# A change to a kernel

A Trainium2 kernel in Tile. Each change is traced through the code before it is run; then its result is given, and at the end why.

## The reference

~~~python
import numpy as np
import jax
import jax.numpy as jnp
def _softmax(x, axis=-1):
    return jax.nn.softmax(x, axis=axis)
def _gelu(x):
    return jax.nn.gelu(x, approximate=True)
def _silu(x):
    return jax.nn.silu(x)
def _sigmoid(x):
    return jax.nn.sigmoid(x)
def _layernorm(x, axis=-1, eps=1e-5):
    m = jnp.mean(x, axis=axis, keepdims=True)
    v = jnp.var(x, axis=axis, keepdims=True)
    return (x - m) / jnp.sqrt(v + eps)
def _scatter_add(tgt, idx, src, axis=0):
    return tgt.at[idx].add(src)
def _segment_sum(src, seg, n):
    return jax.ops.segment_sum(src, seg, n)
kernel_name = 'mk_adj_resnorm_d4_adj_512_45ee3c'
def setup_inputs(seed: int = 0):
    np.random.seed(seed)
    _w = jnp.asarray
    def _rec_inputs():
        import jax
        import jax.numpy as jnp
        _gk = jax.random.key(seed)
        x = 4.136e-05 + 0.9999 * jax.random.normal(jax.random.fold_in(_gk, 1), (2708, 512), jnp.float32)
        _a = jax.random.bernoulli(jax.random.fold_in(_gk, 2), 0.00295421, (2708, 2708))
        _a = jnp.logical_or(_a, jnp.swapaxes(_a, -1, -2))
        _af = _a.astype(jnp.float32)
        adj = _af
        return x, adj
    x, adj = _rec_inputs()
    def _L0_gnn_setup():
        import jax, jax.numpy as jnp
        import numpy as np
        N = 16384
        D_IN = 512
        D_OUT = 512
        AVG_DEG = 32.0
        key = jax.random.key(seed)
        k1, k2, k3, k4 = jax.random.split(key, 4)
        p = AVG_DEG / N
        adjacency = (jax.random.uniform(k1, (N, N)) < p).astype(jnp.float32)
        adjacency = jnp.maximum(adjacency, adjacency.T)
        node_degree = jnp.sum(adjacency, axis=1, keepdims=True) + 1.0
        x = jax.random.normal(k2, (N, D_IN), dtype=jnp.float32)
        W = jax.random.normal(k3, (D_IN, D_OUT), dtype=jnp.float32) * (1.0 / np.sqrt(D_IN))
        b = jax.random.normal(k4, (D_OUT,), dtype=jnp.float32) * 0.01
        return {'x': x, 'adjacency': adjacency, 'node_degree': node_degree, 'W': W, 'b': b}
    _L0_gnn_all = _L0_gnn_setup()
    _L0_gnn_in = {k: v for k, v in _L0_gnn_all.items() if k in ('W', 'b', )}
    del _L0_gnn_all
    def _L1_gnn_setup():
        import jax, jax.numpy as jnp
        import numpy as np
        EPS = 1e-08
        key = jax.random.key(seed)
        k1, k2, k3, k4 = jax.random.split(key, 4)
        N, IN, OUT = (8192, 512, 512)
        x = jax.random.normal(k1, (N, IN), dtype=jnp.float32)
        adj = jax.random.uniform(k2, (N, N), dtype=jnp.float32)
        W = jax.random.normal(k3, (OUT, IN), dtype=jnp.float32) * (1.0 / np.sqrt(IN))
        b = jax.random.normal(k4, (OUT,), dtype=jnp.float32) * 0.01
        return {'x': x, 'adj': adj, 'W': W, 'b': b}
    _L1_gnn_all = _L1_gnn_setup()
    _L1_gnn_in = {k: v for k, v in _L1_gnn_all.items() if k in ('W', 'b', )}
    del _L1_gnn_all
    def _L2_gnn_setup():
        import jax, jax.numpy as jnp
        import numpy as np
        N = 8192
        D = 512
        L = 2
        NEG_SLOPE = 0.01
        def _gat_layer(x, W, adj):
            proj = x @ W
            Wh, Ws = jnp.split(proj, 2, axis=-1)
            scores = Wh @ Ws.T
            a = jax.nn.softmax(scores, axis=-1) * adj
            out = a @ Wh
            out = out + x
            return jax.nn.leaky_relu(out, NEG_SLOPE)
        key = jax.random.key(seed)
        k1, k2, k3 = jax.random.split(key, 3)
        inputs = jax.random.normal(k1, (N, D), dtype=jnp.float32)
        adj = jax.random.randint(k2, (N, N), 0, 2).astype(jnp.float32)
        W_stack = jax.random.normal(k3, (L, D, 2 * D), dtype=jnp.float32) * (1.0 / np.sqrt(D))
        return {'inputs': inputs, 'adj': adj, 'W_stack': W_stack}
    _L2_gnn_all = _L2_gnn_setup()
    _L2_gnn_in = {k: v for k, v in _L2_gnn_all.items() if k in ('W_stack', )}
    del _L2_gnn_all
    def _L3_gnn_setup():
        import jax, jax.numpy as jnp
        import numpy as np
        N = 8192
        D_IN = 512
        HEADS = 8
        DPH = 512 // HEADS
        EDGE_P = 0.01
        key = jax.random.key(seed)
        k1, k2, k3 = jax.random.split(key, 3)
        H = jax.random.normal(k1, (N, D_IN), dtype=jnp.float32)
        adj = (jax.random.uniform(k2, (N, N)) < EDGE_P).astype(jnp.float32)
        limit = float(np.sqrt(6.0 / (D_IN + DPH)))
        W = jax.random.uniform(k3, (HEADS, D_IN, DPH), jnp.float32, -limit, limit)
        b = jnp.zeros((HEADS, DPH), jnp.float32)
        return {'H': H, 'adj': adj, 'W': W, 'b': b}
    _L3_gnn_all = _L3_gnn_setup()
    _L3_gnn_in = {k: v for k, v in _L3_gnn_all.items() if k in ('W', 'b', )}
    del _L3_gnn_all
    return {
        "x": x,
        "adj": adj,
        "L0_gnn_W": _L0_gnn_in["W"],
        "L0_gnn_b": _L0_gnn_in["b"],
        "L1_gnn_W": _L1_gnn_in["W"],
        "L1_gnn_b": _L1_gnn_in["b"],
        "L2_gnn_W_stack": _L2_gnn_in["W_stack"],
        "L3_gnn_W": _L3_gnn_in["W"],
        "L3_gnn_b": _L3_gnn_in["b"],
    }
def reference(x, adj, L0_gnn_W, L0_gnn_b, L1_gnn_W, L1_gnn_b, L2_gnn_W_stack, L3_gnn_W, L3_gnn_b):
    import jax
    import jax.numpy as jnp
    def _L0_gnn_ref(x, adjacency, node_degree, W, b):
        import jax, jax.numpy as jnp
        import numpy as np
        N = 16384
        D_IN = 512
        D_OUT = 512
        AVG_DEG = 32.0
        n = adjacency.shape[0]
        a_hat = adjacency + jnp.eye(n, dtype=adjacency.dtype)
        dinv = jax.lax.rsqrt(node_degree)
        a_norm = dinv * a_hat * dinv
        pooled = a_norm @ x + x
        return jax.nn.relu(pooled @ W + b)
    def _L1_gnn_ref(x, adj, W, b):
        import jax, jax.numpy as jnp
        import numpy as np
        EPS = 1e-08
        deg = adj.sum(axis=1)
        dis = (deg + EPS) ** (-0.5)
        a_norm = dis[:, None] * adj * dis[None, :]
        h = a_norm @ x
        return h @ W.T + b
    def _L2_gnn_ref(inputs, adj, W_stack):
        import jax, jax.numpy as jnp
        import numpy as np
        N = 8192
        D = 512
        L = 2
        NEG_SLOPE = 0.01
        def _gat_layer(x, W, adj):
            proj = x @ W
            Wh, Ws = jnp.split(proj, 2, axis=-1)
            scores = Wh @ Ws.T
            a = jax.nn.softmax(scores, axis=-1) * adj
            out = a @ Wh
            out = out + x
            return jax.nn.leaky_relu(out, NEG_SLOPE)
        x = inputs
        for l in range(W_stack.shape[0]):
            x = _gat_layer(x, W_stack[l], adj)
        return x
    def _L3_gnn_ref(H, adj, W, b):
        import jax, jax.numpy as jnp
        import numpy as np
        N = 8192
        D_IN = 512
        HEADS = 8
        DPH = 512 // HEADS
        EDGE_P = 0.01
        H_ = jnp.einsum('nd,hde->hne', H, W)
        out = jnp.einsum('nm,hme->hne', adj, H_) + b[:, None, :]
        return jnp.transpose(out, (1, 0, 2)).reshape(H.shape[0], HEADS * DPH)
    deg = jnp.maximum((adj != 0).astype(jnp.float32).sum(-1), 1.0)
    x = _layernorm(x + _L0_gnn_ref(x, adj, deg[..., None], L0_gnn_W, L0_gnn_b), axis=-1)
    x = _layernorm(x + _L1_gnn_ref(x, adj, L1_gnn_W, L1_gnn_b), axis=-1)
    x = _layernorm(x + _L2_gnn_ref(x, adj, L2_gnn_W_stack), axis=-1)
    x = _layernorm(x + _L3_gnn_ref(x, adj, L3_gnn_W, L3_gnn_b), axis=-1)
    return x
~~~

## The kernel

This version passes the check below. Parts that the changes do not touch are left out, as marked.

~~~python
from contextlib import ExitStack
import concourse.bass as bass
import concourse.tile as tile
from concourse import mybir
from concourse.masks import make_identity
from concourse._compat import with_exitstack
FP = mybir.dt.float32
FR = mybir.dt.float32r
BF = mybir.dt.bfloat16
I32 = mybir.dt.int32
U8 = mybir.dt.uint8
AF = mybir.ActivationFunctionType
# ... lines 13 to 16 left out
P = 128
N = 2708
D = 512
NB = 22
NP = NB * P
DC = D // P
BANK = 512
CH = [(0, 512), (512, 512), (1024, 512), (1536, 512), (2048, 384), (2432, 276)]
GROUPS = [(0, 4), (4, 8), (8, 12), (12, 16), (16, 19), (19, 22)]
GW = 256
NG = NP // GW
SW = 452
SCHUNKS = [(c, min(SW, N - c)) for c in range(0, N, SW)]
QUARTERS, QW = 4, P // 4
ONLY, REST = 2, 4
# ... lines 32 to 38 stand in the diff
def rows_of(i):
    return min(P, N - i * P)
class Ordered:
# ... lines 42 to 65 left out
class Kernel:
    def __init__(self, ctx, tc, x_in, x_t, adj, adj_t, w0, b0, w1, b1, w2, w2_t, w3, b3, out):
# ... lines 68 to 73 left out
        const = ctx.enter_context(tc.tile_pool(name="const", bufs=1))
        self.small = ctx.enter_context(tc.tile_pool(name="small", bufs=4))
        scratch = ctx.enter_context(tc.tile_pool(name="scratch", bufs=1, space=DRAM))
        tile_ = lambda name, shape, dt: const.tile(shape, dt, tag=name, name=name)
        self.ident = tile_("ident", [P, P], FP)
        self.ones = tile_("ones", [P, P], FP)
        self.ones_b = tile_("ones_b", [P, P], BF)
        self.rdeg = tile_("rdeg", [P, NB], FP)
        self.dis = tile_("dis", [P, NB], FP)
        self.nbad = len(CH) * NB
        self.bad = tile_("bad", [P, self.nbad + NB], FP)
# ... lines 85 to 92 stand in the diff
        self.saved = [
            [scratch.tile([P, D], FP, tag=f"x{s}_{i}", name=f"x{s}_{i}") for i in range(NB)]
            for s in range(3)
# ... lines 96 to 99 left out
        self.masks = [
            scratch.tile([P, NB, w], U8, tag=f"mask{k}", name=f"mask{k}")
            for k, (_, w) in enumerate(CH)
        ]
        self.turned = [
            [
                scratch.tile([P, DC, w], FP, tag=f"t{s}_{k}", name=f"t{s}_{k}")
                for k, (_, w) in enumerate(CH)
# ... lines 108 to 110 left out
    def constants(self, page):
# ... lines 112 to 114 left out
        nc.gpsimd.memset(self.ones_b, 1.0)
        nc.gpsimd.memset(self.feeds, 0.0)
        for q in range(QUARTERS):
# ... lines 118 to 132 stand in the diff
            out=self.since,
            in_=self.since,
            pattern=[[-1, P]],
# ... lines 136 to 140 left out
    def load_w(self, pool, src, width, name, bufs=1):
        w = pool.tile([P, DC, width], FP, tag="w", name=name, bufs=bufs)
        self.nc.gpsimd.dma_start(w, src.rearrange("(c p) f -> p c f", p=P))
        return w
    def rsqrt(self, dst, src, eps, nc=None):
        nc = nc or self.nc
        p, n = dst.shape
# ... lines 148 to 156 left out
        nc.vector.tensor_mul(dst, y, t)
    def layernorm(self, dst, r, nc=None):
# ... lines 159 to 168 left out
        ps = pool.tile([P, DC, P], FP, tag="tr", name=f"tr_{name}")
# ... lines 170 to 173 left out
        ps = pool.tile([P, D], FP, tag="mm", name=f"mm_{name}")
# ... lines 175 to 179 left out
    def attention(self, before, after):
        nc, tc, small = self.nc, self.tc, self.small
        with ExitStack() as ctx:
# ... lines 183 to 186 left out
            rows, turned, wpool = pool("rows", 4), pool("turned", 3), pool("wpool", 1)
# ... lines 188 to 193 left out
            wst = gat.tile([P, DC, N], FP, tag="wst", name="wst")
# ... lines 195 to 197 left out
            def scores(i):
# ... lines 199 to 203 left out
                for k, (c0, cw) in enumerate(SCHUNKS):
                    sp = ps_mm.tile([P, D], FP, tag="mm", name=f"sp{i}_{k}")
# ... lines 206 to 236 left out
            def weigh(i):
                s = smat[i % 2]
                acc = ps_acc.tile([P, D], FP, tag="acc", name=f"acc2_{i}")
                groups = [list(range(c, min(c + 4, NB))) for c in range(0, NB, 4)]
                def turn_group(k):
                    ps = ps_tr.tile([P, 4, P], FP, tag="tr", name=f"etr{i}_{k}")
                    et = etp.tile([P, 4, P], FP, tag="et", name=f"et{i}_{k}")
                    n = len(groups[k])
                    for q, c in enumerate(groups[k]):
                        nc.tensor.transpose(ps[:, q, :], s[:, bass.ts(c, P)], self.ident)
                    if k % 2:
                        nc.vector.tensor_copy(et[:, :n, :], ps[:, :n, :])
                    else:
                        nc.scalar.copy(et[:, :n, :], ps[:, :n, :])
                    return et
                et = turn_group(0)
                for k, group in enumerate(groups):
                    ahead = turn_group(k + 1) if k + 1 < len(groups) else None
                    for q, c in enumerate(group):
                        nc.tensor.matmul(
                            acc, et[:, q, :], z[c], start=(c == 0), stop=(c == NB - 1)
                        )
                    et = ahead
                return acc
            def finish(i, acc, rden, last):
                r = rows.tile([P, D], FP, tag="row", name=f"r2_{i}")
# ... lines 263 to 266 left out
                first = rows.tile([P, D], FP, tag="before", name=f"xb{i}", bufs=2)
# ... lines 268 to 272 left out
            for layer in range(2):
                w = self.load_w(wpool, self.w2[layer], 2 * D, f"w_2{layer}")
                for i in range(NB):
                    ps = self.transposed(ps_tr, x[i], f"x{i}")
                    xt = turned.tile([P, DC, P], FP, tag="t", name=f"xt{i}")
                    nc.scalar.copy(xt, ps)
                    ws = rows.tile([P, D], FP, tag="row", name=f"ws{i}")
# ... lines 280 to 293 left out
    def general(self):
        nc, tc, small = self.nc, self.tc, self.small
        ones, ones_b, rdeg, dis = self.ones[:, 0:1], self.ones_b[:, 0:1], self.rdeg, self.dis
        def layer(number, source, weights, scale, bias, epilogue):
            with ExitStack() as ctx:
# ... lines 299 to 302 left out
                rows, turned = pool("g_rows", 4), pool("g_turned", 3)
# ... lines 304 to 312 left out
                for i in range(NB):
                    xt = turned.tile([P, DC, P], FP, tag="t", name=f"g_xt{i}")
# ... lines 315 to 320 left out
                def count(g, at):
                    some = ap.tile([P, NB, GW], BF, tag="some", name=f"some{g}", bufs=1)
                    part = ap.tile([P, GW], FP, tag="part", name=f"part{g}")
# ... lines 324 to 330 left out
                            ps = ps_mm.tile([P, 2], FP, tag="mm", name=f"deg{i}")
# ... lines 332 to 368 left out
                        r = rows.tile([P, D], FP, tag="row", name=f"g_r{number}_{i}")
# ... lines 370 to 394 left out
    def other_weights(self):
        nc = self.nc
        with self.tc.tile_pool(name="ps_bad", bufs=1, space=PSUM) as ps_bad:
            total = self.small.tile([P, 1], FP, tag="bad_sum", name="bad_sum")
# ... lines 399 to 405 left out
    c0, cw = CH[k]
# ... lines 407 to 412 left out
def cost(columns):
    return 4 * columns / 2400
class Layer:
    def __init__(self, number, source, weights, bias):
        self.number, self.source, self.weights, self.bias = number, source, weights, bias
        self.hi, self.lo = [None] * NB, [None] * NB
        self.rows = [None] * NB
        self.acc, self.ht, self.done, self.part = {}, {}, {}, {}
# ... lines 421 to 424 left out
        self.layers, self.before, self.phase = layers, None, 0
        self.seq = [
            (ly, k, g) for ly in layers for k in range(len(CH)) for g in range(len(GROUPS))
        ]
class Fast:
    def __init__(self, kernel):
        self.k, self.tc = kernel, kernel.tc
        self.nc = Ordered(kernel.tc)
    def page(self, name, dtype=FP, shape=(P, BANK)):
        return self.pages.tile(list(shape), dtype, tag="page", name=name)
    def wide(self, name, shape=(P, D + P)):
        return self.wides.tile(list(shape), FP, tag="wide", name=name)
    def bank(self, half, name, shape=(P, BANK)):
        return self.banks[half % 2].tile(list(shape), FP, tag="bank", name=name)
    def run(self):
        kernel, nc = self.k, self.nc
        with ExitStack() as ctx:
            pool = lambda name, bufs, **kw: ctx.enter_context(
                self.tc.tile_pool(name=name, bufs=bufs, reuse_waits="tile", **kw)
            )
            self.pages, self.wides = pool("pages", PAGES), pool("wides", WIDES)
            self.small, self.lists = pool("small_f", 4), pool("lists", 1)
            self.banks = [pool(f"banks{h}", 4, space=PSUM) for h in range(2)]
            given = [kernel.x_in[bass.ts(i, P), :] for i in range(NB)]
            l0 = Layer(0, given, kernel.w0, kernel.b0)
            l1 = Layer(1, kernel.saved[0], kernel.w1, kernel.b1)
            l3 = Layer(3, kernel.saved[2], kernel.w3, kernel.b3)
            self.attention = attention = Attention(self)
            self.jobs, self.due, self.other = [], None, 1
            run = Run(l0, l1)
            for t in range(len(run.seq)):
                self.step(run, t)
# ... lines 457 to 467 stand in the diff
                l3.rows[j] = attention.made[j]
            self.prepare(*run.seq[8])
            for t in range(8, len(run.seq)):
                self.step(run, t)
            ly, k = run.before
            for i, n, ps in self.project(ly, k):
                self.finish(ly, k, [(i, n, self.combine(ly, i, n, ps))])
    def work(self, engine):
        while self.jobs:
            if self.due is None:
                self.due = next(self.jobs[0])
            if self.due != engine:
                return
            self.due = next(self.jobs[0], None)
            if self.due is not None:
                return
            self.jobs.pop(0)
    def early(self, run):
        seq = run.seq
        self.load(*seq[0])
        self.load(*seq[1])
        yield True
        self.prepare(*seq[0])
        for t in range(8):
            ly, k, g = seq[t]
            self.load(*seq[t + 2])
            if t == 4:
                self.load_weights(ly)
            if t < 7:
                self.prepare(*seq[t + 1])
            for j in range(*GROUPS[g]):
                self.multiply(ly, k, g, [j])
                self.attention.advance(2 * cost(CH[k][1]))
                yield True
            if g == 3:
                ly.begun[k] = [self.page(f"begun{k}_{d}") for d in range(DC)]
                for d, t in enumerate(ly.begun[k]):
                    (self.nc.vector.tensor_copy if d % 2 else self.nc.scalar.copy)(
                        t[:, : CH[k][1]], ly.acc[k][d][:, : CH[k][1]]
                    )
    def layernorm(self, rows):
        nc, small = self.nc, self.small
        m = len(rows)
        mv = small.tile([P, DC, 2], FP, tag="mv", name="mv")
        if any(n < P for _, _, n in rows):
            nc.vector.memset(mv, 1.0)
        for q, (r, _, n) in enumerate(rows):
# ... lines 515 to 517 left out
        y = small.tile([P, DC], FP, tag="y", name="y")[:, :m]
        self.rsqrt(y, mv[:, :m, 1], LN_EPS)
        for q, (r, o, n) in enumerate(rows):
# ... lines 521 to 526 stand in the diff
        y = small.tile([P, DC], FP, tag="rs_y", name="rs_y")[:p, :n]
        t = small.tile([P, DC], FP, tag="rs_t", name="rs_t")[:p, :n]
        v = small.tile([P, DC], FP, tag="rs_v", name="rs_v")[:p, :n]
# ... lines 530 to 535 left out
        nc.vector.tensor_mul(dst, y, t)
    def turn(self, rows, k, half, name, dst, queue):
        nc, cw = self.nc, CH[k][1]
        for c in range(DC):
            ps = self.bank(half, f"tr_{name}_{c}")
            for q, (r, n) in enumerate(rows):
# ... lines 542 to 546 left out
            queue.dma_start(dst[:, c, :], t[:, :cw])
    def load_weights(self, ly):
        nc = self.nc
        ly.w = []
# ... lines 551 to 554 left out
        ly.bt = self.page(f"bias{ly.number}")
# ... lines 556 to 560 left out
    def halve(self, ly, j):
        nc = self.nc
        hi = self.page(f"xh{ly.number}_{j}", FR)
        lo = self.page(f"xl{ly.number}_{j}", FR)
# ... lines 565 to 568 left out
        ly.hi[j], ly.lo[j], ly.rows[j] = hi, lo, None
    def load(self, ly, k, g):
        c0, cw = CH[k]
# ... lines 572 to 595 left out
        if ly.number == 0 and g == 2:
            xt = [self.page(f"xt{k}_{c}") for c in range(DC)]
# ... lines 598 to 601 left out
        nc, (c0, cw) = self.nc, CH[k]
# ... lines 603 to 629 left out
        nc, cw = self.nc, CH[k][1]
# ... lines 631 to 660 left out
    def multiply(self, ly, k, g, only=None):
        nc, cw = self.nc, CH[k][1]
# ... lines 663 to 665 left out
        if blocks[0] in starts:
            half = 0 if two and blocks[0] == 0 else k
# ... lines 668 to 681 left out
    def degrees(self, ly, k, g):
        nc, cw = self.nc, CH[k][1]
# ... lines 684 to 690 left out
        both = ly.both
        ps = self.bank(k + 1, f"deg{k}")
# ... lines 693 to 706 left out
        xt = ly.done["xt", k]
        for c in range(DC):
            nc.gpsimd.tensor_mul(xt[c][:, :cw], xt[c][:, :cw], dg[:, :cw])
# ... lines 710 to 712 left out
    def evict(self, ly, k):
        nc, cw = self.nc, CH[k][1]
        ly.ht[k] = ht = []
        xt = ly.done.pop(("xt", k), None)
        for d in range(DC):
            t = self.page(f"ht{ly.number}_{k}_{d}")
            if xt:
                nc.vector.tensor_add(t[:, :cw], ly.acc[k][d][:, :cw], xt[d][:, :cw])
# ... lines 721 to 726 left out
            ht.append(t)
        del ly.acc[k]
    def project(self, ly, k):
# ... lines 730 to 735 stand in the diff
                    ps[:n],
                    ly.ht[k][c][:, lo : lo + n],
                    ly.w[c],
# ... lines 739 to 741 left out
            parts.append((i, n, ps))
        return parts
    def residual(self, ly, k):
        for i, _, _ in blocks_of(k):
# ... lines 746 to 748 left out
    def biased(self, ly, k):
        for i, _, n in blocks_of(k):
            x = ly.done["xres", i]
# ... lines 752 to 757 stand in the diff
        scale = (self.k.rdeg if ly.number == 0 else self.k.dis)[:n, i : i + 1]
        r = self.page(f"r{ly.number}_{i}")
        nc.vector.scalar_tensor_tensor(r[:n], ps[:n], scale, ly.bt[:n], ALU.mult, ALU.add)
# ... lines 761 to 765 left out
    def finish(self, ly, k, parts):
        nc, out = self.nc, []
        for i, n, x in parts:
# ... lines 769 to 771 left out
            out.append((i, o, n))
        self.layernorm([(x, o, n) for (_, n, x), (_, o, _) in zip(parts, out)])
        for i, o, n in out:
            if ly.number == 3:
                nc.sync.dma_start(self.k.out[i * P : i * P + n, :], o[:n])
            else:
                rows = n if ly.number else P
                nc.gpsimd.dma_start(self.k.saved[ly.number][i][:rows], o[:rows])
        return out
    def before_products(self, run, t):
        seq = run.seq
        ly, k, g = seq[t]
# ... lines 784 to 808 left out
    def step(self, run, t):
        ly, k, g = run.seq[t]
        self.other = (k + 1) % 2
        self.before_products(run, t)
        if ly.number == 0 and (k, g) == (1, 0):
            self.attention.blank()
        if ly.number == 1 and k == len(CH) - 1 and g in (2, 3, 4):
            self.attention.begin(g - 2)
        self.multiply(ly, k, g)
        self.work("PE")
        if run.before:
            self.ends(run, run.phase)
            run.phase += 1
        if not run.before or run.phase > 2:
            self.work("DVE")
        if g == (4 if ly.number == 3 and k < 2 else 3):
            self.residual(ly, k)
            if k == len(CH) - 1 and ly is not run.layers[-1]:
                self.load_weights(run.layers[1])
        if g == len(GROUPS) - 1:
            if ly.number == 3:
# ... lines 830 to 835 stand in the diff
                self.jobs.append(self.index(k))
    def ends(self, run, g):
        nc, (ly, k) = self.nc, run.before
        if g == 0:
            run.parts = self.project(ly, k)
            run.x = []
        if g in (0, 1):
            some = run.parts[:2] if g == 0 else run.parts[2:]
            run.x += [(i, n, self.combine(ly, i, n, ps)) for i, n, ps in some]
        if g == 1:
            run.o = self.finish(ly, k, run.x)
            if ly.number == 0 and k == len(CH) - 1:
                for i, o, _ in run.o:
                    run.layers[1].rows[i] = o
        if ly.number == 1 and g == 2:
            rows = [(o, n) for _, o, n in run.o]
            self.turn(rows, k, k, f"x2t{k}", self.k.turned[0][k], nc.gpsimd)
    def index(self, k):
        nc, kernel = self.nc, self.k
        i0, n, nq = CH[k][0] // P, len(blocks_of(k)), QUARTERS
        tile_ = lambda tag, shape, dt: self.lists.tile(shape, dt, tag=tag, name=f"{tag}{k}")
        one, four = [P, n, NB], [P, n, nq, NB]
        flat = lambda t: t.rearrange("p n q j -> p (n q) j")
        def running(f):
            m = f.shape[1]
# ... lines 861 to 924 left out
        for q, (i, _, _) in enumerate(blocks_of(k)):
            room = sum(t >= nq * ONLY for ts in lists_of(i) for t in ts) * P
            nc.vector.tensor_scalar(
                kernel.bad[:, kernel.nbad + i : kernel.nbad + i + 1],
# ... lines 929 to 934 left out
        whole, part = (self.page(f"{t}{k}", I32, one) for t in ("whole", "part"))
        row, which = tile_("row", one, BF), tile_("which", one, BF)
        nc.vector.tensor_scalar_add(whole, place, float(FAR))
        nc.vector.tensor_single_scalar(part, whole, P - 1, op=ALU.bitwise_and)
        nc.vector.tensor_copy(row, part)
        nc.vector.tensor_single_scalar(part, whole, 7, op=ALU.arith_shift_right)
        nc.vector.tensor_copy(which, part)
        sums = tile_("sums", [P, n, 2 * LISTS], FP)
        ps = None
        for q in range(n + 1):
            if q < n:
                rows, both = self.one_hot(i0 + q, row[:, q, :], which[:, q, :])
# ... lines 947 to 950 left out
            yield "PE"
            ps = self.bank(self.other, f"list{i0 + q}", (P, 2 * LISTS))
# ... lines 953 to 960 stand in the diff
            yield "DVE"
        t = tile_("list", [P, n, LISTS], FP)
        nc.vector.scalar_tensor_tensor(
            t, sums[:, :, LISTS:], float(P), sums[:, :, :LISTS], ALU.mult, ALU.add
        )
        nc.vector.tensor_scalar_add(kernel.givers[:, i0 : i0 + n, :], t, float(NP - 1))
    def one_hot(self, s, row, which):
        nc, kernel = self.nc, self.k
# ... lines 969 to 990 stand in the diff
    def __init__(self, ly, k):
        self.ly, self.k, self.cw = ly, k, CH[k][1]
        self.name = f"{ly.number}_{k}"
        self.blocks = blocks_of(k)
        self.s, self.masks, self.ends = [], {}, []
# ... lines 996 to 998 left out
        for q, (i, _, _) in enumerate(self.blocks):
# ... lines 1000 to 1002 left out
        self.first_fetch = self.to_fetch[0]
class AttentionLayer:
    def __init__(self, number, pairs):
        self.number, self.pairs = number, pairs
        self.w, self.mixed, self.xt, self.wst = [], [], {}, {}
class Attention:
    AHEAD = WIDES - 1
    def __init__(self, fast):
        self.f, self.k, self.nc = fast, fast.k, fast.nc
        self.page, self.bank = fast.page, fast.bank
# ... lines 1013 to 1024 left out
        self.layers = [AttentionLayer(a, self.pairs[a]) for a in range(2)]
        self.clock, self.fetch_free, self.pending = 0.0, 0.0, []
# ... lines 1027 to 1035 left out
    def begin(self, step):
# ... lines 1037 to 1070 left out
    def load_xt(self, ly, k):
        if k >= len(CH) or k in ly.xt:
            return
        ly.xt[k] = xt = []
        for c in range(DC):
            t = self.page(f"xt2_{ly.number}_{k}_{c}")
            self.nc.sync.dma_start(
                t[:, : CH[k][1]], self.k.turned[ly.number][k][:, c, :]
            )
            xt.append(t)
    def project(self, ly, k):
        for _ in self.project_steps(ly, k):
            pass
    def project_steps(self, ly, k):
        nc, a, cw = self.nc, ly.number, CH[k][1]
        xt = ly.xt[k]
        ly.wst[k] = []
        for m in range(DC):
            ps = self.bank(0, f"wst{a}_{k}_{m}")
            for c in range(DC):
                nc.tensor.matmul(
                    ps[:, :cw],
                    ly.mixed[c][:, bass.ts(m, P)],
                    xt[c][:, :cw],
                    start=(c == 0),
                    stop=(c == DC - 1),
                )
            t = self.page(f"wst_sb{a}_{k}_{m}")
            nc.scalar.copy(t[:, :cw], ps[:, :cw])
            ly.wst[k].append(t)
# ... lines 1101 to 1108 stand in the diff
                    ly.w[c],
# ... lines 1110 to 1123 stand in the diff
        for c in range(DC):
            t = self.page(f"xs{ch.name}_{c}")
            self.nc.sync.dma_start(
                t[:, : ch.cw], self.k.turned[ch.ly.number][ch.k][:, c, :]
            )
            ch.xt.append(t)
    def scores(self, ch, j):
# ... lines 1131 to 1148 stand in the diff
            ch.top = self.page(f"top{ch.name}")
            self.nc.vector.tensor_max(ch.top[:, :cw], ch.s[0][:, :cw], s[:, :cw])
        elif j > 1:
            self.nc.vector.tensor_max(ch.top[:n, :cw], ch.top[:n, :cw], s[:n, :cw])
    def shift_rows(self, ch):
        nc = self.nc
        ps = self.bank(1, f"tr_top{ch.name}", (P, DC, P))
        for q, (_, lo, n) in enumerate(ch.blocks):
            nc.tensor.transpose(ps[:n, q, :], ch.top[:, lo : lo + n], self.k.ident)
        mx = self.f.small.tile([P, DC], FP, tag="mx", name=f"mx{ch.name}")
        ch.wide = self.page(f"wide{ch.name}", FP, (P, DC, P))
        for q0, q1, n in self.parts(ch):
            nc.vector.tensor_reduce(mx[:n, q0:q1], ps[:n, q0:q1, :], AX.X, ALU.max)
            nc.vector.tensor_copy(
                ch.wide[:n, q0:q1, :],
                mx[:n, q0:q1].unsqueeze(2).to_broadcast([n, q1 - q0, P]),
            )
    def parts(self, ch):
        full = ch.cw // P
        return [p for p in ((0, full, P), (full, len(ch.blocks), ch.cw % P)) if p[0] < p[1]]
    def shift_columns(self, ch):
        nc = self.nc
        ps = self.bank(1, f"tr_mx{ch.name}")
        for q, (_, lo, n) in enumerate(ch.blocks):
            nc.tensor.transpose(ps[:, lo : lo + n], ch.wide[:n, q, :], self.k.ident[:n, :n])
        ch.shift = self.page(f"shift{ch.name}")
        nc.scalar.copy(ch.shift[:, : ch.cw], ps[:, : ch.cw])
    def load_masks(self, ch):
        for j0, j1 in GROUPS:
# ... lines 1178 to 1184 left out
        nc, v, cw = self.nc, ch.softened, ch.cw
# ... lines 1186 to 1220 left out
    def divisor(self, ch):
        nc = self.nc
        ps = self.bank(1, f"den{ch.name}", (P, DC))
        for q, (_, lo, w) in enumerate(ch.blocks):
            nc.tensor.matmul(
                ps[:w, q : q + 1],
                ch.sum[:, lo : lo + w],
# ... lines 1228 to 1231 left out
        ch.rden = self.f.small.tile([P, DC], FP, tag="rden", name=f"rden{ch.name}")
        for q0, q1, w in self.parts(ch):
            nc.vector.reciprocal(ch.rden[:w, q0:q1], ps[:w, q0:q1])
    def fetch(self, ch):
        q, t = ch.to_fetch.pop(0)
        g = self.f.wide(f"g{ch.name}_{q}_{t}")
        i = ch.blocks[q][0]
        self.nc.gpsimd.indirect_dma_start(
            out=g,
            out_offset=None,
            in_=ch.ly.pairs[ch.k % 2].rearrange("r j d -> (r j) d"),
# ... lines 1243 to 1249 stand in the diff
        count = sum(len(c.fetched) for c in self.chunks)
        for c in self.chunks:
            while c.to_fetch:
# ... lines 1253 to 1256 left out
    def advance(self, us):
        self.clock += us
        while self.pending and self.pending[0][0] <= self.clock:
            self.pending.pop(0)[1]()
    def later(self, us, what):
        self.pending.append((self.clock + us, what))
        self.pending.sort(key=lambda a: a[0])
    def weigh(self, wait=False):
        nc = self.nc
        self.fetch_ahead()
        ch = next((c for c in self.chunks if c.to_weigh), None)
        if ch is None:
            return False
        q, ts, first, last = ch.to_weigh[0]
        if len(ch.fetched) < len(ts):
            return False
        if ch.fetched[len(ts) - 1][1] > self.clock and not wait:
            return False
        ch.to_weigh.pop(0)
        if ch.rden is None:
            self.divisor(ch)
        i, _, w = ch.blocks[q]
        gs = [ch.fetched.pop(0)[0] for _ in ts]
        if first:
            ch.acc = self.bank(1, f"acc{ch.name}_{q}")
            ch.x = self.page(f"xr{ch.name}_{q}")
            given = self.k.saved[1] if ch.ly.number == 0 else self.k.between
            nc.sync.dma_start(ch.x[:w], given[i][:w])
            if ch.ly.number == 1:
                ch.first = self.page(f"x1{ch.name}_{q}")
                nc.sync.dma_start(ch.first[:w], self.k.saved[1][i][:w])
        c = (q % 2) * D
        for h, g in enumerate(gs):
            lo, m = (0, w) if len(gs) == 1 else (h * QW, QW)
            nc.tensor.matmul(
                ch.acc[lo : lo + m],
                g[:, c + lo : c + lo + m],
                g[:, P - (q % 2) * P : P - (q % 2) * P + D],
                start=first,
                stop=last,
            )
        self.advance(cost(D) if len(gs) == 1 else 1.1)
        if last:
            before = getattr(ch, "first", None)
            self.later(1.5, lambda a=(ch, q, ch.acc, ch.x, before): self.end(*a))
        self.fetch_ahead()
        return True
    def end(self, ch, q, acc, x, first):
        nc, (i, _, w) = self.nc, ch.blocks[q]
# ... lines 1306 to 1312 left out
        if ch.ly.number == 1:
            nc.vector.tensor_add(r[:w], r[:w], first[:w])
            ch.ends.append((r, w))
            if q == len(ch.blocks) - 1:
                self.f.layernorm([(r, r, w) for r, w in ch.ends])
                for (i, _, _), (r, _) in zip(ch.blocks, ch.ends):
                    nc.sync.dma_start(self.k.saved[2][i], r)
                    self.made[i] = r
            return
        nc.sync.dma_start(self.k.between[i], r)
        ch.ends.append((r, w))
        if q == len(ch.blocks) - 1:
            self.later(
                5,
                lambda: self.f.turn(
                    ch.ends, ch.k, 1, f"x2b{ch.k}", self.k.turned[1][ch.k], nc.sync
                ),
            )
    def run(self, next_layer):
        f = self.f
        f.other = 1
        chunks = [[Chunk(ly, k) for k in range(len(CH))] for ly in self.layers]
        for k in range(2, len(CH)):
            self.load_xt(self.layers[0], k)
# ... lines 1337 to 1345 stand in the diff
    def layer(self, ly, chunks, fill):
        f = self.f
        self.chunks, self.made = chunks, {}
        for k, ch in enumerate(chunks):
            old = chunks[k - 1] if k else None
            for j in range(NB):
                if old and j == 0:
                    self.load_masks(old)
                if old and j >= 3:
                    if j == 3 and k >= 3:
                        while chunks[k - 3].to_weigh:
                            self.weigh(True)
                    for _ in range(1 + j % 2):
# ... lines 1359 to 1370 stand in the diff
                if j:
                    self.greatest(ch, j - 1)
                for _ in range(3):
                    if not self.weigh():
# ... lines 1375 to 1379 left out
            while f.jobs:
                f.work("PE")
                f.work("DVE")
        last = chunks[-1]
        self.load_masks(last)
        self.greatest(last, NB - 1)
        self.until(self.clock + 3, fill)
        self.shift_rows(last)
        self.until(self.clock + 3, fill)
        self.shift_columns(last)
        done = self.clock + 2
        while last.softened <= NB:
# ... lines 1392 to 1394 left out
        while any(c.to_weigh for c in chunks):
            if not self.weigh() and not next(fill, False):
                assert self.weigh(True)
        while self.pending:
            if not next(fill, False):
                self.pending.pop(0)[1]()
        for _ in fill:
            pass
    def until(self, clock, fill):
        while self.clock < clock:
            if not self.weigh() and not next(fill, False):
                return
    def second(self, first):
        ly = self.layers[1]
        mixing = self.mix(1)
        next(mixing)
        self.load_w(ly)
        self.load_xt(ly, 0)
# ... lines 1413 to 1425 stand in the diff
    ctx: ExitStack,
    tc: tile.TileContext,
# ... lines 1428 to 1440 left out
):
    kernel = Kernel(ctx, tc, x_in, x_t, adj, adj_t, w0, b0, w1, b1, w2, w2_t, w3, b3, out)
    Fast(kernel).run()
    with tc.If(kernel.other_weights() > 0):
        kernel.general()
def kernel(
    x, adj, L0_gnn_W, L0_gnn_b, L1_gnn_W, L1_gnn_b, L2_gnn_W_stack, L3_gnn_W, L3_gnn_b
):
# ... lines 1449 to 1469 left out
    for name, a in given.items():
        a = np.ascontiguousarray(a)
        arrays[f"in_{name}"] = a
        args.append(
            nc.dram_tensor(
# ... lines 1475 to 1477 left out
    args.append(nc.dram_tensor("out", (N, D), FP, kind="ExternalOutput").ap())
# ... lines 1479 to 1482 left out
~~~

## The check

Each version is built for the chip and then run in the instruction-level simulator with its race detector on. The run must end, and the outputs must be finite and agree with the reference within bounds. A version can fail by a data race, a semaphore race, a deadlock, NaN or inf, wrong values, a read of memory that it has not written, or a refusal by the build. The simulator fills memory that was never written with NaN and refuses most reads of bytes that still belong to an earlier tile. Tile gives a tile its slot at its first write; tiles of one tag take their slots in the order in which the code first writes them, while other ready work may be reordered; a deadlock over slots is found when the kernel is built.

## Change 1, to the kernel above

~~~diff
--- before.py
+++ after.py
@@ -32,7 +32,7 @@
 LISTS = QUARTERS * ONLY + REST
 PAD = 16
 FAR = 4096
-PAGES, WIDES = 81, 11
+PAGES, WIDES = 82, 11
 LN_EPS = 1e-5
 DEG_EPS = 1e-8
 SLOPE = 0.01
@@ -85,8 +85,7 @@
         self.feeds = tile_("feeds", [P, NB, QUARTERS, NB], BF)
         self.givers = tile_("givers", [P, NB, LISTS], I32)
         self.base = tile_("base", [P, QUARTERS], FP)
-        self.upto = tile_("upto", [P, P, 8], BF)
-        self.which = tile_("which_c", [P, LISTS, NB], BF)
+        self.upto = tile_("upto", [P, P], BF)
         self.node = tile_("node", [P, 1], FP)
         self.block = tile_("block", [P, NB], BF)
         self.since = tile_("since", [P, P], BF)
@@ -118,15 +117,12 @@
             nc.gpsimd.memset(self.base[:, q : q + 1], float(q * ONLY * P - FAR))
         for dst, pattern, base, per_row in (
             (self.upto, [[1, P]], 0, 0),
-            (self.which, [[1, LISTS]], 0, 0),
             (self.node, [[0, 1]], 1 - P, 1),
             (self.block, [[1, NB]], 1 - NB, 0),
         ):
             w = dst.shape[1]
             whole = page("count", I32)[:, :w]
             nc.gpsimd.iota(whole, pattern=pattern, base=base, channel_multiplier=per_row)
-            if len(dst.shape) == 3:
-                whole = whole.unsqueeze(2).to_broadcast(list(dst.shape))
             nc.gpsimd.tensor_copy(dst, whole)
         nc.gpsimd.memset(self.since, -1.0)
         nc.gpsimd.affine_select(
@@ -457,11 +453,11 @@
             attention.project(attention.layers[0], 0)
             for g in range(3):
                 self.ends(run, g)
-                if g == 0:
+                if g == 1:
                     attention.project(attention.layers[0], 1)
             run = Run(l3)
             run.seq = [(l3, k, g) for k in range(2) for g in range(4)]
-            run.seq += [(l3, k, g) for k in range(2) for g in (4, 5)]
+            run.seq += [(l3, k, g) for g in (4, 5) for k in range(2)]
             run.seq += [(l3, k, g) for k in range(2, len(CH)) for g in range(len(GROUPS))]
             attention.run(self.early(run))
             for j in range(GROUPS[4][0], NB):
@@ -521,6 +517,18 @@
             nc.vector.tensor_scalar(
                 o[:n], r[:n], mv[:n, q, 0:1], y[:n, q : q + 1], ALU.subtract, ALU.mult
             )
+    def few(self, half, name, n, columns, weights, moving):
+        ps = self.bank(half, name)
+        for c in range(DC):
+            self.nc.tensor.matmul(
+                ps[c * QW : c * QW + n, :columns], weights(c), moving(c), start=True, stop=True
+            )
+        return ps
+    def total(self, dst, ps, n, columns):
+        part = lambda c: ps[c * QW : c * QW + n, :columns]
+        self.nc.vector.tensor_copy(dst, part(0))
+        for c in range(1, DC):
+            self.nc.vector.tensor_add(dst, dst, part(c))
     def rsqrt(self, dst, src, eps):
         nc, small = self.nc, self.small
         p, n = dst.shape
@@ -730,6 +738,17 @@
         nc = self.nc
         parts = []
         for i, lo, n in blocks_of(k):
+            if n <= QW:
+                ps = self.few(
+                    k,
+                    f"mm{ly.number}_{i}",
+                    n,
+                    D,
+                    lambda c: ly.ht[k][c][:, lo : lo + n],
+                    lambda c: ly.w[c],
+                )
+                parts.append((i, n, ps))
+                continue
             ps = self.bank(k, f"mm{ly.number}_{i}")
             for c in range(DC):
                 nc.tensor.matmul(
@@ -752,6 +771,10 @@
             self.nc.vector.tensor_add(x[:n], x[:n], ly.bt[:n])
     def combine(self, ly, i, n, ps):
         nc, x = self.nc, ly.done.pop(("xres", i))
+        if n <= QW:
+            t = self.page(f"mm_sb{ly.number}_{i}")
+            self.total(t[:n], ps, n, D)
+            ps = t
         if ly.number == 3:
             nc.vector.tensor_add(x[:n], x[:n], ps[:n])
             return x
@@ -830,6 +853,9 @@
                 self.biased(ly, k)
             if ly.number == 0:
                 self.degrees(ly, k, g)
+            while run.before and run.phase < 2:
+                self.ends(run, run.phase)
+                run.phase += 1
             self.evict(ly, k)
             run.before, run.phase = (ly, k), 0
             if ly.number == 1:
@@ -953,8 +979,8 @@
             for j in range(NB):
                 nc.tensor.matmul(
                     ps,
-                    rows[j // 8][:, :, j % 8],
-                    both[:, :, j],
+                    rows[j // 8][:, j % 8, :],
+                    both[:, j, :],
                     start=(j == 0),
                     stop=(j == NB - 1),
                 )
@@ -969,22 +995,25 @@
         rows = []
         for j0 in range(0, NB, 8):
             w = min(8, NB - j0)
-            at_row = self.page(f"at_row{s}_{j0}", BF, (P, P, 8))
+            at_row = self.page(f"at_row{s}_{j0}", BF, (P, 8, P))
             nc.vector.tensor_tensor(
-                at_row[:, :, :w],
-                kernel.upto[:, :, :w],
-                row[:, j0 : j0 + w].unsqueeze(1).to_broadcast([P, P, w]),
+                at_row[:, :w, :],
+                kernel.upto.unsqueeze(1).to_broadcast([P, w, P]),
+                row[:, j0 : j0 + w].unsqueeze(2).to_broadcast([P, w, P]),
                 ALU.is_equal,
             )
             rows.append(at_row)
-        tile_ = lambda tag, w: self.lists.tile([P, w, NB], BF, tag=tag, name=f"{tag}{s}", bufs=2)
+        tile_ = lambda tag, w: self.lists.tile([P, NB, w], BF, tag=tag, name=f"{tag}{s}", bufs=2)
         hit, both = tile_("hit", LISTS), tile_("both", 2 * LISTS)
         nc.vector.tensor_tensor(
-            hit, kernel.which, which.unsqueeze(1).to_broadcast([P, LISTS, NB]), ALU.is_equal
+            hit,
+            kernel.upto[:, :LISTS].unsqueeze(1).to_broadcast([P, NB, LISTS]),
+            which.unsqueeze(2).to_broadcast([P, NB, LISTS]),
+            ALU.is_equal,
         )
-        nc.vector.tensor_scalar_mul(both[:, :LISTS, :], hit, kernel.node[:, 0:1])
+        nc.vector.tensor_scalar_mul(both[:, :, :LISTS], hit, kernel.node[:, 0:1])
         nc.vector.tensor_mul(
-            both[:, LISTS:, :], hit, kernel.block.unsqueeze(1).to_broadcast([P, LISTS, NB])
+            both[:, :, LISTS:], hit, kernel.block.unsqueeze(2).to_broadcast([P, NB, LISTS])
         )
         return rows, both
 class Chunk:
@@ -1101,8 +1130,15 @@
             self.advance(DC * cost(cw))
             yield True
         for i, lo, n in blocks_of(k):
-            ps = self.bank(0, f"z{a}_{i}")
-            for c in range(DC):
+            z = self.page(f"z_sb{a}_{i}")
+            if n <= QW:
+                ps = self.f.few(
+                    0, f"z{a}_{i}", n, D, lambda c: xt[c][:, lo : lo + n], lambda c: ly.w[c]
+                )
+                self.f.total(z[:n], ps, n, D)
+            else:
+                ps = self.bank(0, f"z{a}_{i}")
+            for c in range(DC if n > QW else 0):
                 nc.tensor.matmul(
                     ps[:n],
                     xt[c][:, lo : lo + n],
@@ -1110,14 +1146,14 @@
                     start=(c == 0),
                     stop=(c == DC - 1),
                 )
-            z = self.page(f"z_sb{a}_{i}")
-            nc.vector.tensor_copy(z[:n], ps[:n])
+            if n > QW:
+                nc.vector.tensor_copy(z[:n], ps[:n])
             for b in range(2):
                 nc.sync.dma_start(
                     ly.pairs[b][:, i * P : i * P + n, P : P + D].rearrange("r j d -> j r d"),
                     z[:n].unsqueeze(1).to_broadcast([n, 2, D]),
                 )
-            self.advance(DC * cost(D))
+            self.advance((DC if n > QW else 1) * cost(D))
             yield True
     def load_moving(self, ch):
         ch.xt = []
@@ -1131,18 +1167,27 @@
         nc, n, cw = self.nc, rows_of(j), ch.cw
         kc = next(k for k in range(len(CH)) if j * P < CH[k][0] + CH[k][1])
         lo = j * P - CH[kc][0]
-        ps = self.bank(0, f"sp{ch.name}_{j}")
+        s = self.page(f"s{ch.name}_{j}")
+        ch.s.append(s)
+        wst, name = ch.ly.wst[kc], f"sp{ch.name}_{j}"
+        if n <= QW:
+            ps = self.f.few(
+                0, name, n, cw, lambda c: wst[c][:, lo : lo + n], lambda c: ch.xt[c][:, :cw]
+            )
+            self.f.total(s[:n, :cw], ps, n, cw)
+            self.advance(cost(cw))
+            return
+        ps = self.bank(0, name)
         for c in range(DC):
             nc.tensor.matmul(
                 ps[:n, :cw],
-                ch.ly.wst[kc][c][:, lo : lo + n],
+                wst[c][:, lo : lo + n],
                 ch.xt[c][:, :cw],
                 start=(c == 0),
                 stop=(c == DC - 1),
             )
-        s = self.page(f"s{ch.name}_{j}")
-        ch.s.append(s)
         nc.scalar.copy(s[:n, :cw], ps[:n, :cw])
+        self.advance(DC * cost(cw))
     def greatest(self, ch, j):
         n, cw, s = rows_of(j), ch.cw, ch.s[j]
         if j == 1:
@@ -1243,7 +1288,7 @@
             in_offset=bass.IndirectOffsetOnAxis(ap=self.k.givers[:, i, t : t + 1], axis=0),
             element_offset=(q // 2) * NP * (D + 2 * P) + (q % 2) * P,
         )
-        begin = max(self.fetch_free, self.clock + (8 if (q, t) == ch.first_fetch else 0))
+        begin = max(self.fetch_free, self.clock + (16 if (q, t) == ch.first_fetch else 0))
         self.fetch_free = begin + 1.15
         ch.fetched.append((g, self.fetch_free + 6))
     def fetch_ahead(self):
@@ -1337,9 +1382,8 @@
             self.load_xt(self.layers[0], k + 1)
             if k == len(CH) - 1:
                 self.load_moving(chunks[0][0])
-            for _ in self.project_steps(self.layers[0], k):
-                f.work("PE")
-                f.work("DVE")
+            for n, _ in enumerate(self.project_steps(self.layers[0], k)):
+                f.work(("PE", "DVE")[n % 2])
         for ly in self.layers:
             fill = self.second(chunks[1][0]) if ly.number == 0 else next_layer
             self.layer(ly, chunks[ly.number], fill)
@@ -1359,12 +1403,11 @@
                         if old.softened <= NB:
                             self.soften(old)
                 self.scores(ch, j)
-                self.advance(DC * cost(ch.cw))
                 f.work("PE")
                 f.work("DVE")
                 if j == 4 and k + 1 < len(chunks):
                     self.load_moving(chunks[k + 1])
-                if j == 18 and k + 1 == len(chunks):
+                if j == 13 and k + 1 == len(chunks):
                     next(fill)
                 if old and j == 0:
                     self.greatest(old, NB - 1)
@@ -1413,13 +1456,12 @@
         yield True
         yield from mixing
         for k in range(len(CH)):
-            if k + 1 < len(CH) - 1:
-                self.load_xt(ly, k + 1)
-            if k == len(CH) - 1:
+            if k + 1 == len(CH) - 1:
                 while self.pending:
                     self.pending.pop(0)[1]()
-                self.load_xt(ly, k)
                 self.load_moving(first)
+            if k + 1 < len(CH):
+                self.load_xt(ly, k + 1)
             yield from self.project_steps(ly, k)
 @with_exitstack
 def kernel_body(
~~~

### Trace

1. Hunks in order.
- `PAGES` goes from 81 to 82.
- `upto` shrinks to `[P, P]`; `which_c` and its constant fill go.
- `project(layers[0], 1)` moves behind `ends(run, 1)`.
- Layer 3's order becomes (0,4), (1,4), (0,5), (1,5).
- New `few` and `total` are used in `project`, `combine`, `project_steps` and `scores`.
- `step` flushes phases before `evict`.
- The one-hot axes are swapped in `at_row`, `hit` and `both`.
- The fetch clock guess goes from 8 to 16; `work` alternates engines; `advance` moves into `scores`; the first `next(fill)` moves to j 13.
- `second` loads xt of chunk 5 and the first moving chunk one chunk earlier.

2. Space. One page is 512·4 = 2048 B. `upto` falls from 128·8·2 = 2048 B to 256 B, freeing 1792 B; `which_c` was 12·22·2 = 528 B. Freed 2320 B, added 2048 B, so the total falls by 272 B before padding. `at_row` is 8·128·2 = 2048 B, still one page. `hit` and `both` keep their element counts. The build has no new space reason to refuse.

3. Constants. Does every reader of `upto` find written bytes? The loop gives w = 128, iota `[[1, P]]`, and a copy to bf16; 0..127 is exact in bf16. `upto[:, :LISTS]` is 0..11, the same values the removed `which_c` held. The printed use of `kernel.which` is replaced.

4. One-hot. `at_row[:, :w, :]` is [128, w, 128], comparing `upto` at the last index with `row[j0 + m]`. For j0 = 16, w = 6, and the matmuls take j = 16..21 through `rows[2][:, j % 8, :]`, indices 0..5, all written. `both[:, :, :LISTS]` and `both[:, :, LISTS:]` cover 0..11 and 12..23; the matmul takes `both[:, j, :]`, width 24, against `ps` of 24 columns. Row m and list l land at the same positions as before. The operands are dense or stepped SBUF views with start partition 0, legal on VectorE.

5. `few`. Only block 21 has n <= 32: 2708 − 2688 = 20. Outputs are partitions 0..19, 32..51, 64..83 and 96..115. The stationary operand is [128, 20], the moving one [128, 512] or [128, cw], at most one bank. Does one `start=True` spoil another product? The Trainium skill's PSUM page puts the zero region at bank × 32-partition quadrant, and each product has its own quadrant, with no later accumulation. All use K = 128, so no two row tiles meet in a bank; matmuls also complete in order. Start partitions 0/32/64/96 are legal column tiles.

6. `total`. `tensor_copy(dst, part(0))`, then three adds of `dst` (SBUF, partition 0) with `part(c)` (PSUM, partition 32c). Each add has one PSUM input, within the limit of one. The quadrant hazard in the skill's VectorE page concerns two SBUF inputs; here there is one. Tile tracks the in-place `dst` chain and the bank. Every row 0..19 of all four quadrants was written, so no unwritten PSUM is read. Rounding order changes only slightly.

7. Callers. `project` returns `ps` holding four partial products; does every consumer sum them? `combine` does when n <= QW, for layers 0, 1 and 3, and replaces `ps` by the page `t`. The closing loop after the last step also calls `combine`. In `project_steps` the ordinary loop runs zero times for n = 20 and its copy is guarded, so `z[:20]` comes from `total`. In `scores` the early return comes after `ch.s.append(s)` and its own advance. The lambdas capture `lo` but are called immediately.

8. Layer 3 order. Early steps t = 0..7 end with `begun` copies for chunks 0 and 1, and load seq[8] and seq[9], now (0,4) and (1,4). At t = 8 chunk 0 accumulates in half 0, at t = 9 chunk 1 in half 1: all eight banks. Does anything else want a bank before t = 10? `run.before` is None until then, so `ends` does not run. The bodies of `prepare` and `before_products` are left out. At t = 10 chunk 0 finishes and `evict` drains half 0. At t = 11 `ends(0)` projects chunk 0 in half 0 and the new while loop runs `ends(1)`, so phase is 2 before chunk 1 is evicted. At t = 12 chunk 2 starts in half 0, after the combines. Without that loop chunk 0 would have lost its finish; it is there.

9. In the first run each chunk has six steps, so phase is already at least 3 at the next evict and the loop does nothing. `residual` for chunk 1 moves to t = 9, keyed by block index, before `biased` at t = 11. Keys do not collide.

10. Page slots. Around t = 11 both orders hold chunk 0's ht, x and o and chunk 1's xres and begun. The new one adds `mm_sb`, one short-lived page, only for chunk 5. An exact live count depends on omitted lines, so a slot deadlock stays possible, though `PAGES` gained one. Earlier `next(fill)` at j 13 adds layer weights and xt while old score pages are being released; unsettled likewise.

11. Jobs. Chunks 2..5 yield 8+8+7+7 = 30 times, now 30 single `work` calls. A call whose engine does not match `due` returns harmlessly. Could a list be fetched before its `givers` are written? Chunk 0's index job is first in the queue. Further fetches wait for weighing, which begins no earlier than k = 1, after `while f.jobs` drains the rest at the end of chunk 0. The exact fetch gate is left out.

12. `second`. At k = 4 the pending calls are flushed and xt 5 is read from `turned[1][5]`. Have all layer-0 weighs finished by then? Chunks 0..3 of fill cost about 4·8·3.4 = 109 µs on the model clock, plus mixing. Remaining fetches at the tail, roughly 50 at 1.15 µs plus the 16 µs guess, are about 75 µs, and weighing itself uses part of that. Fill therefore reaches k = 4 after the last weigh. The flush loop pops `end`, which appends the turn, and the loop then pops that too, before `load_xt(ly, 5)`. This closes on estimate, not on a guard.

13. Moving `project(.., 1)` behind `ends(1)` swaps page order only: it reads chunk 1's xt, and `ends(2)` still turns chunk 5 before chunk 5's xt is loaded later in `attention.run`.

14. Forecast: no certain fault is found. The riskiest new access is the quadrant read of `ps[c * QW : c * QW + n]`, closed by the four `start=True` products in `few` and the sum in `combine`. The remaining doubts are page slots (D) first, then the early xt 5 read (G). The version is expected to pass.

Verdict before the run: it passes the check (chance of passing: 80 in 100).

### Result

The version produced NaN or inf.

~~~text
NonfiniteError: x2_12_132 has 65536 nan elements, 100%
~~~

## Trying a fix

The message names `x2_12`, the scratch tile `saved[2][12]` of `[P, D]`. Its 128 · 512 = 65536 elements are all NaN, which points to a whole tile read before its write. Layer 3 takes `kernel.saved[2]` as source, and block 12 opens `GROUPS[3]`. In `early`, the first `next(fill)` loads groups 0 and 1; four products of group 0 later, the sixth call reaches t = 1 and loads `seq[3]`, likely reading this tile (the body of `load` is left out). Chunk 3 writes it only in `end` of its last block. Nothing ties the two but the clock: the guess of 16 holds weighing back, so `until` takes fill steps instead. The guess most likely set it off. A repair must finish the source blocks before their load. A guard in `early` keeps every new number. `second` relies on the same estimate before xt 5, so its flush gets a weighing loop.

~~~diff
--- before.py
+++ after.py
@@ -479,13 +479,21 @@
                 return
             self.jobs.pop(0)
+    def load_made(self, ly, k, g):
+        attention = self.attention
+        while g < 4 and any(j not in attention.made for j in range(*GROUPS[g])):
+            if attention.pending:
+                attention.pending.pop(0)[1]()
+            else:
+                assert attention.weigh(True)
+        self.load(ly, k, g)
     def early(self, run):
         seq = run.seq
-        self.load(*seq[0])
-        self.load(*seq[1])
+        self.load_made(*seq[0])
+        self.load_made(*seq[1])
         yield True
         self.prepare(*seq[0])
         for t in range(8):
             ly, k, g = seq[t]
-            self.load(*seq[t + 2])
+            self.load_made(*seq[t + 2])
             if t == 4:
                 self.load_weights(ly)
@@ -1458,4 +1466,6 @@
         for k in range(len(CH)):
             if k + 1 == len(CH) - 1:
+                while any(c.to_weigh for c in self.chunks):
+                    assert self.weigh(True)
                 while self.pending:
                     self.pending.pop(0)[1]()
~~~

Blocks 0 to 15 now enter `made`, and so are written to `saved[2]`, before layer 3's load is emitted. Chunk 3 is softened by then, so `weigh(True)` should find its fetches. Forced weighing shifts the page and bank order slightly, and a slot deadlock could show. Groups 4 and 5 stay unguarded because `made` seems to supply their rows. The loop in `second` should find nothing left. The NaN should go; slots are the main doubt. Chance of passing: 77 in 100.

The patched version passed the check.

The run confirms that the NaN goes once blocks 0 to 15 are in `made` before their loads. It does not single out the guess of 16 or j == 13 as the trigger. The guard in `early` cures the fault by having the missing stores traced before the loads; the patched version was not run on a chip. The loop in `second` was never tested alone, so it is not proven. Of the `load_xt` reads it covers xt 5 only: `self.load_xt(ly, 0)` and the earlier `self.load_xt(ly, k + 1)` reads still rest on the clock. That groups 4 and 5 need no guard is a guess at left-out lines. The body of `load` is left out too, but the tile that the message names and the pass with the guard before it both fit a read there.

## Why change 1 failed

Tile orders a read behind writes already traced, not behind one traced later. So the store to a DRAM tile has to be issued, in the order in which the code runs at build time, before the load that takes it.

Before the change no printed line gave chunk 3 that order either. In the last chunk, k = 5, `while chunks[k - 3].to_weigh` forces only chunk 2; for chunk 3 the order seems to have come from the clock numbers.

On a chip. The load would read stale DRAM and compute wrong rows (not run).

The trace in hindsight. No step followed `early` against `end`. Step 8 mentions "Early steps t = 0..7" only for banks, the `begun` copies and the loads of seq[8] and seq[9], and step 10 treats the earlier `next(fill)` as a matter of slots. The producer of `saved[2]` was never sought, although `self.made[i] = r` and `self.load(*seq[t + 2])` are printed.

Step 12 met the same kind of dependence in `second` and closed it "on estimate, not on a guard", which is no closure. The patched version adds a weighing loop at that xt 5 read, but no run tested it alone, and nothing shows that the read was at fault. Step 14 then ranked slots and the xt 5 read as the doubts, missing the unguarded reader of `saved[2]`.

To carry over. When a change alters a build-time clock guess or the start of a fill generator, list each DRAM read the generator issues and show that its store is traced first, by a line that forces it or by following the build-time clock exactly; a rough time estimate does not show it.
